# A change to a kernel

A Trainium2 kernel in raw Bass. Each change is traced through the code before it is run; then its result is given, and at the end why.

## The inputs

The reference program's inputs, by name, type and shape:

~~~text
x: float32 [32, 64, 512]
ctx_4096: float32 [32, 64, 512]
mask_1x1xSxS2_ff0: float32 [1, 1, 64, 64]
g_xattn: float32 [1]
g_ffn: float32 [1]
L0_xattn_Wq: float32 [4096, 512]
L0_xattn_Wk: float32 [1024, 512]
L0_xattn_Wv: float32 [1024, 512]
L0_xattn_Wo: float32 [512, 4096]
L0_xattn_q_norm_w: float32 [128]
L0_xattn_k_norm_w: float32 [128]
L0_ffn_gate_w: float32 [16, 512]
L0_ffn_w_gate_up: float32 [16, 256, 512]
L0_ffn_w_down: float32 [16, 512, 128]
L0_ffn_shared_w_gate_up: float32 [1024, 512]
L0_ffn_shared_w_down: float32 [512, 512]
~~~

## The kernel

This version passes the check below. Parts that the changes do not touch are left out, as marked.

~~~python
from contextlib import ExitStack
import numpy as np
import concourse.bass as bass
from concourse import mybir
F32 = mybir.dt.float32
F32R = mybir.dt.float32r
BF16 = mybir.dt.bfloat16
I32 = mybir.dt.int32
U32 = mybir.dt.uint32
ALU = mybir.AluOpType
ACT = mybir.ActivationFunctionType
AX = mybir.AxisListType.X
P = 128
B, S, D = 32, 64, 512
T = B * S
KD = D // P
H, KVH, HD = 32, 8, 128
HG = H // KVH
NT = T // P
CT = 2 * P
NC = T // CT
CB = CT // S
STEPS = KVH * NC
E, EI = 16, 128
SI = 512
NB = (2 * T + E * (P - 1)) // P
PAIRS = (NB - 3) // 2
YT = 8
EPS = 1e-5
LN2_GROUPS = ((0, 4), (4, 8), (8, 14), (14, 16))
PLACE = (2, 1, 3, 0)
KV_PIECES = ((0, 1024), (1024, 2048), (2048, 4096), (4096, 6144), (6144, 8192))
def build(nc, x, ctxT, wk, wv, w_att, w_shd, mask, g_x, g_f, q_w, k_w, gate, w_gu, w_dn, out):
# ... lines 34 to 45 stand in the diff
        def sem(name):
            return ctx.enter_context(nc.semaphore(name))
        ident = sb("ident", [P, P])
        mhalf = sb("mhalf", [P, 16])
        maskb = sb("maskb", [P, S])
        gcol = sb("gcol", [P, 2])
        tg = sb("tg", [P, 2])
        qkw = sb("qkw", [P, 2])
        wqk = sb("wqk", [P, 1])
        tri = sb("tri", [P, P])
        trib = sb("trib", [P, P], BF16)
        onesb = sb("onesb", [P, P], BF16)
        ones = sb("ones", [P, E])
        iota_e = sb("iota_e", [P, E])
# ... lines 60 to 65 stand in the diff
            hT = sb("hT", [P, NC, 2, KD, CT], F32R, a)
        with ExitStack() as a:
            act_hl = sb("act_hl", [P, 4, 4, 2, 512], F32R, a)
        with ExitStack() as a:
            sb("below_h2_first", [P, 4096], F32, a)
            h2_first = sb("h2_first", [P, 4, D], F32, a)
        wgu = sb("wgu", [P, E, KD * 2 * EI])
        with ExitStack() as a:
            W = [[sb(f"w{p}{'hl'[q]}", [P, 4096], F32R, a) for q in range(2)] for p in range(2)]
        with ExitStack() as a:
# ... lines 76 to 79 left out
            ye = [sb(f"ye{q}", [P, D], F32, a) for q in range(2)]
            dn_hi = sb("dn_hi", [P, 2048], F32R, a)
            with ExitStack() as b:
                dn_raw = sb("dn_raw", [P, 2048], F32, b)
            dn_lo = sb("dn_lo", [P, 2048], F32R, a)
# ... lines 85 to 87 left out
        with ExitStack() as a:
            sb("below_lgT", [P, 2 * 4096], F32, a)
            lgT = sb("lgT", [3 * E, T], F32, a)
        wpad = sb("wpad", [P, 4 * 4096])
        with ExitStack() as a:
# ... lines 93 to 102 left out
            xt = [sb(f"xt{q}", [P, D], F32, a) for q in range(2)]
            h1 = sb("h1", [P, D], F32, a)
# ... lines 105 to 124 left out
            sm = sb("sm", [P, 8], F32, a)
            rc = sb("rc", [P, 8], F32, a)
        with ExitStack() as a:
            h2 = [sb(f"h2{q}", [P, D], F32, a) for q in range(4)]
            ohr = sb("ohr", [P, 2, NT, P], BF16, a)
        with ExitStack() as a:
            sb("below_ohb", [P, 3 * T], F32, a)
            ohb = sb("ohb", [P, 2, NT, 2, NB], BF16, a)
            tokn = sb("tokn", [P, 2, NT], F32, a)
            tokp = sb("tokp", [P, 1], F32, a)
# ... lines 135 to 141 stand in the diff
        rsm = sb("rsm", [P, NT])
        rsr = sb("rsr", [P, NT])
        cw = sb("cw", [P, 2, NT])
        slf = sb("slf", [P, 2, NT])
        sli = sb("sli", [P, 2, NT], I32)
        nbk = sb("nbk", [P, E])
        endb = sb("endb", [P, E])
        stb = sb("stb", [P, E])
        slr = sb("slr", [P, 2, NT])
        slri = sb("slri", [P, 2, NT], I32)
        ebf = sb("ebf", [1, NB])
        ebi = sb("ebi", [1, NB], I32)
        ebw = sb("ebw", [1, NB], I32)
# ... lines 155 to 162 left out
        with ExitStack() as a:
            xg01 = [sb(f"xg{q}", [P, D], F32, a) for q in range(2)]
# ... lines 165 to 168 left out
        sgt = [sb(f"sgt{q}", [P, D]) for q in range(1)]
        aft = [sb(f"aft{q}", [P, D]) for q in range(1)]
# ... lines 171 to 174 left out
        setup_in, ident_ok, pool_const, const_act, const_dve = (
            sem("setup_in"), sem("ident_ok"), sem("pool_const"), sem("const_act"), sem("const_dve"))
        ctx_in, x_in, k_stored, v_stored = sem("ctx_in"), sem("x_in"), sem("k_stored"), sem("v_stored")
        kvw_in = [sem(f"kvw_in{q}") for q in range(len(KV_PIECES))]
        kvw_hi, kvw_lo, ctx_hi, ctx_lo = sem("kvw_hi"), sem("kvw_lo"), sem("ctx_hi"), sem("ctx_lo")
        k_done, k_sq, k_ss, k_var, k_rt, kn_done = (
            sem("k_done"), sem("k_sq"), sem("k_ss"), sem("k_var"), sem("k_rt"), sem("kn_done"))
        v_done, v_evac, kT_done, kT_evac = sem("v_done"), sem("v_evac"), sem("kT_done"), sem("kT_evac")
        ln_st, ln_mv, ln_var, ln_rt, h_done, hT_done, hT_hi, hT_lo = (
            sem("ln_st"), sem("ln_mv"), sem("ln_var"), sem("ln_rt"), sem("h_done"), sem("hT_done"),
            sem("hT_hi"), sem("hT_lo"))
        w0_in, w_hi, w_lo, acc_zero = sem("w0_in"), sem("w_hi"), sem("w_lo"), sem("acc_zero")
        wr_in, kt_in, vt_in = sem("wr_in"), sem("kt_in"), sem("vt_in")
        q_done, q_copy, q_sq, ss_done, q_var, q_rt = (
            sem("q_done"), sem("q_copy"), sem("q_sq"), sem("ss_done"), sem("q_var"), sem("q_rt"))
        s_done, s_scaled, s_masked, s_max, s_sub, s_exp, s_sum, s_rcp, p_ready = (
            sem("s_done"), sem("s_scaled"), sem("s_masked"), sem("s_max"), sem("s_sub"), sem("s_exp"),
            sem("s_sum"), sem("s_rcp"), sem("p_ready"))
        ss_turned, v_split, pT_hi = sem("ss_turned"), sem("v_split"), sem("pT_hi")
        pT_done, pT_evac, pv_done, a_hi, a_lo, o_done, acc_done = (
            sem("pT_done"), sem("pT_evac"), sem("pv_done"), sem("a_hi"), sem("a_lo"), sem("o_done"),
            sem("acc_done"))
        x3_in, x1_done, st_done, mv_done, var3, rt3, nb_ok, h2_done, h2_act, h2_stored, h2T_done, h2T_hi, h2T_lo = (
            [sem("x3_in0"), sem("x3_in1")], sem("x1_done"), sem("st_done"), sem("mv_done"), sem("var3"), sem("rt3"),
            sem("nb_ok"), sem("h2_done"), sem("h2_act"), [sem(f"h2_stored{q}") for q in range(4)], sem("h2T_done"), sem("h2T_hi"), sem("h2T_lo"))
        shd_in, shd_hi, shd_lo = sem("shd_in"), sem("shd_hi"), sem("shd_lo")
        g_in, g_hi_ok, g_lo_ok, lg_done, lg_evac, lgt_done = (
            sem("g_in"), sem("g_hi_ok"), sem("g_lo_ok"), sem("lg_done"), sem("lg_evac"), sem("lgt_done"))
# ... lines 203 to 209 stand in the diff
        wgu_in, wgu_last, wdn_in = sem("wgu_in"), sem("wgu_last"), sem("wdn_in")
        xg_in, xgT_done, xgT_evac, eg_done, e_sil, e_act, eT_done, eT_evac, ed_done, ye_ok, y_st = (
            [sem(f"xg_in{q}") for q in range(3)], sem("xgT_done"), sem("xgT_evac"), sem("eg_done"),
# ... lines 213 to 219 stand in the diff
            return h2_first[:, n, :] if n < 4 else h2[n % 4][:]
        def group_of(n):
            return 1 + sum(n >= n1 for n0, n1 in LN2_GROUPS)
        def h2_ready(n):
            if n < 4:
                return h2_act, n + 1
# ... lines 226 to 232 stand in the diff
                if z == 3:
                    sp.dma_start(xt[0][:], x[0]).then_inc(x_in, 16)
                src = (wk, wv)[c0 // 4096][:, c0 % 4096:c0 % 4096 + c1 - c0]
                sp.dma_start(accf[:, c0:c1], src).then_inc(kvw_in[z], 16)
            sp.dma_start(qkw[:, 0:1], q_w).then_inc(setup_in, 16)
            sp.dma_start(qkw[:, 1:2], k_w).then_inc(setup_in, 16)
            for j, g in enumerate((g_x, g_f)):
                sp.dma_start(gcol[:, j:j + 1], g.to_broadcast([P, 1])).then_inc(setup_in, 16)
            for j in range(2):
                sp.dma_start(maskb[j * S:(j + 1) * S, :], mask).then_inc(setup_in, 16)
            for n in range(NT):
# ... lines 244 to 258 left out
                sp.dma_start(v_st[n // 2, n % 2], vo[:].rearrange("p (g t) -> p g t", g=KVH)).then_inc(v_stored, 16)
                sp.wait_ge(kT_evac, 2 * n + 4)
                sp.dma_start(k_st[n // 2, n % 2], ko[:]).then_inc(k_stored, 16)
            sp.wait_ge(v_stored, 16 * NT + 16)
            sp.wait_ge(k_stored, 16 * NT + 16)
# ... lines 264 to 284 left out
            with sp.Fori(0, (STEPS - NC) // 2) as d:
# ... lines 286 to 289 left out
            def store_h2(n):
                sp.wait_ge(*h2_ready(n))
                sp.dma_start(h2_t[n], h2_tile(n)).then_inc(h2_stored[n % 4], 16)
# ... lines 293 to 311 left out
            for q in range(4):
                sp.wait_ge(h2_stored[q], 16 * (NT // 4) + 16)
            def load_gate_up(c, done=wgu_in):
                sp.wait_ge(gu_done, 8 * c + 8)
                sp.dma_start(wgu[:, bass.ds(4 * c, 4), :],
                             w_gu[bass.ds(4 * c, 4)].rearrange("e p n -> p e n")).then_inc(done, 16)
            def load_down(e0):
                sp.dma_start(wdn[:, e0:e0 + 4, :], w_dn[e0:e0 + 4].rearrange("e p n -> p e n")).then_inc(wdn_in, 16)
            load_gate_up(0)
            sp.wait_ge(h2T_done, NT)
            load_down(0)
            load_down(8)
            load_gate_up(1)
            load_gate_up(2)
            sp.wait_ge(slot_ok, 1)
            sp.wait_ge(sidx_done, 1)
            load_down(4)
# ... lines 329 to 348 stand in the diff
        @block.gpsimd
        def _(pool):
            pool.memset(mhalf[:], -0.5).then_inc(pool_const, 1)
            pool.memset(ident[:], 0.0).then_inc(ident_ok, 1)
            pool.wait_ge(ident_ok, 1)
            pool.affine_select(out=ident[:], in_=ident[:], compare_op=ALU.not_equal, fill=1.0, base=0,
                               pattern=[[-1, P]], channel_multiplier=1).then_inc(ident_ok, 1)
            pool.memset(ones[:], 1.0).then_inc(pool_const, 1)
            pool.memset(onesb[:], 1.0).then_inc(pool_const, 1)
            pool.memset(tri[:], 1.0).then_inc(pool_const, 1)
            pool.wait_ge(pool_const, 4)
            pool.affine_select(out=tri[:], in_=tri[:], compare_op=ALU.is_gt, fill=0.0, base=0,
                               pattern=[[1, P]], channel_multiplier=-1).then_inc(pool_const, 1)
            pool.iota(iota_e[:], pattern=[[1, E]], base=0, channel_multiplier=0,
                      allow_small_or_imprecise_dtypes=True).then_inc(pool_const, 1)
            pool.iota(iota_b[:], pattern=[[P, NB]], base=0, channel_multiplier=0,
                      allow_small_or_imprecise_dtypes=True).then_inc(pool_const, 1)
            pool.wait_ge(pool_const, 7)
            with pool.Fori(0, NT) as n:
# ... lines 368 to 374 left out
            pool.wait_ge(v_stored, 16 * NT + 16)
            pool.wait_ge(k_stored, 16 * NT + 16)
# ... lines 377 to 382 left out
            def split_v(j):
                pool.wait_ge(vt_in, 16 * j + 16)
                pool.wait_ge(pv_done, 2 * j + 2)
                pool.sem_inc(pool_mark, 1)
                pool.tensor_copy(vhl[0][:], vt[:]).then_inc(v_split, 1)
                pool.wait_ge(v_split, 2 * j + 1)
                pool.tensor_tensor(vhl[1][:], vt[:], vhl[0][:], ALU.subtract).then_inc(v_split, 1)
# ... lines 390 to 394 left out
            def root_of_variance(z):
                n0, n1 = LN2_GROUPS[z]
                pool.wait_ge(var3, z + 1)
                pool.tensor_tensor(rs3[:, n0:n1], ve3[:, n0:n1], mhalf[:, 0:n1 - n0], ALU.pow).then_inc(rt3, 1)
            with pool.Fori(1, STEPS - 2) as j:
                inverse_root(j)
                split_v(j)
            root_of_variance(0)
            for j in (STEPS - 2, STEPS - 1):
                inverse_root(j)
                split_v(j)
# ... lines 406 to 438 stand in the diff
            return PS[2 + q][:, 0:2 * P].rearrange("p (m n) -> p m n", m=2)
        def pt_odd(x_, q):
            return pt[x_][:].rearrange("p (m q) n -> p m q n", q=2)[:, :, q, P:2 * P]
        def pT_even():
            return PS[6][:].rearrange("p (m n) -> p m n", m=4)
        def pt_even(x_):
            return pt[x_][:, :, 0:P]
        def split_product(pe, dst, l_hi, l_lo, r_hi, r_lo, first, last):
            pe.matmul(dst, l_hi, r_lo, start=first, stop=False)
# ... lines 448 to 450 left out
        def _(pe):
            pe.wait_ge(ident_ok, 2)
            pe.sem_inc(ss_done, 1)
            pe.sem_inc(pv_done, 2)
            def kv_half(j, cp, tt):
                for k in range(KD):
                    if j == 0 and k % 2 == 0:
                        pe.wait_ge(kvw_lo, k // 2 + 1)
                    w = slice((j % 2) * 2048 + k * 512, (j % 2) * 2048 + (k + 1) * 512)
                    ts = slice(tt * P, (tt + 1) * P)
# ... lines 461 to 463 left out
            with pe.Fori(0, NC // 2) as m:
# ... lines 465 to 490 left out
            def q_head(h, hp, pair, w, ks=range(KD)):
                for k in ks:
                    c0 = k * 512 + (2 * hp + h) * P
                    hc = [hT[:, bass.ds(2 * pair, 2), x_, k, :] for x_ in range(2)]
# ... lines 495 to 529 left out
            def probs_v(r, part):
# ... lines 531 to 533 left out
                for bp in range(2):
# ... lines 535 to 537 left out
                    for z, (v_part, p_part) in enumerate(((0, 1), (1, 0), (0, 0))):
                        for b2 in range(2):
                            rows = slice(b2 * S, (b2 + 1) * S)
# ... lines 541 to 549 left out
            def gate_up_half(c, it, u, ks=range(KD)):
                for k in ks:
                    c0 = k * 2 * SI + u * SI + it * P
                    mm = split_product(pe, PS[2 * (it % 2) + u][:], W[0][0][:, c0:c0 + P],
                                       W[0][1][:, c0:c0 + P], hT[:, bass.ds(2 * c, 2), 0, k, :],
                                       hT[:, bass.ds(2 * c, 2), 1, k, :], k == 0, k == KD - 1)
# ... lines 556 to 567 left out
            def step(d, odd, pair_q, w_q, w_before, w_o, q_ready=None, o_ready=None, first=False,
# ... lines 569 to 581 left out
                if not first:
# ... lines 583 to 586 left out
                if first:
# ... lines 588 to 598 left out
                if first:
# ... lines 600 to 608 left out
            def group(d0, p, first=False, last=False):
                i0 = 2 * d0
                step(d0, 0, 0, W[p], W[1 - p], W[1 - p], first=first)
                step(d0, 1, 1, W[p], W[1 - p], W[p], o_ready=i0 + 8)
                with pe.Fori(0, NC // 2 - 2) as t:
# ... lines 614 to 618 left out
            group(0, 0, first=True)
            with pe.Fori(0, KVH // 2 - 1) as gg:
# ... lines 621 to 671 left out
            def down(c, it, tl):
                c0, ts = it * 512, slice(tl * P, (tl + 1) * P)
                return split_product(pe, PS[4 * (c % 2) + tl][:], act_hl[:, c, it, 0, ts], act_hl[:, c, it, 1, ts],
                                     dn_hi[:, c0:c0 + 512], dn_lo[:, c0:c0 + 512], it == 0, it == 3)
            def down_by_slice(c):
                for it in range(4):
                    pe.wait_ge(act_lo, 4 * c + it + 1)
                    for tl in range(4):
                        if it == 0 and c >= 2:
                            pe.wait_ge(sh_done, 4 * (c - 2) + tl + 1)
# ... lines 682 to 684 left out
            def down_by_tile(c):
                pe.wait_ge(act_lo, 4 * c + 4)
                for tl in range(4):
                    pe.wait_ge(sh_done, 4 * (c - 2) + tl + 1)
# ... lines 689 to 723 left out
            pe.wait_ge(ohb_ok, 1)
            for s in range(2):
                pe.wait_ge(ohr_ok, s + 1)
                for n in range(NT):
                    mm = pe.matmul(PS[7][:, 0:2 * NB], ohr[:, s, n, :], ohb[:, s, n].rearrange("p v b -> p (v b)"),
                                   start=(s == 0 and n == 0), stop=(s == 1 and n == NT - 1))
            mm.then_inc(sidx_done, 1)
# ... lines 731 to 737 left out
            def expert_gate_up(b, q, e, ks):
                for k in ks:
                    mm = pe.matmul(PS[2 + q][:, 0:2 * EI], xgT[q][:, k, :],
                                   wgu[:, bass.ds(e, 1), k * 2 * EI:(k + 1) * 2 * EI].rearrange("p a n -> p (a n)"),
# ... lines 742 to 744 left out
            def expert_of(b, early=False):
                e = pe.value_load(ebi[0:1, bass.ds(b, 1)], min_val=0, max_val=E - 1)
                if early:
                    return e, pe.value_load(ebw[0:1, bass.ds(b, 1)], min_val=16, max_val=32)
                return e
            def expert_down(b, q):
                e = expert_of(b)
                pe.wait_ge(eT_evac, b + 1)
                pe.wait_ge(ye_ok, b + 1)
                pe.matmul(PS[5 + q][:], acteT[:], wdn[:, bass.ds(e, 1), :].rearrange("p a n -> p (a n)"),
# ... lines 755 to 763 left out
            pe.wait_ge(wgu_last, loads0)
# ... lines 765 to 768 left out
            def expert_step(b, six, j, early=False):
                q = j % 2
                if not isinstance(b, int) or b + 2 < NB:
                    expert_T(b + 2, 2 * six, j + 2)
                e = expert_of(b + 1, early)
                if early:
                    e, loads = e
                    pe.wait_ge(wgu_last, loads)
# ... lines 777 to 783 left out
                expert_step(b, 0, b, early=True)
            pe.wait_ge(wgu_last, 32)
            for b in range(2, 6):
                expert_step(b, 0, b)
            with pe.Fori(1, NB // 6) as six:
                for j in range(6):
                    expert_step(6 * six + j, six, j)
            for b in range(NB - NB % 6, NB - 1):
                expert_step(b, b // 6, b % 6)
# ... lines 793 to 799 stand in the diff
            pe.wait_ge(sidx_ok, 1)
            down_by_slice(1)
            down_by_slice(2)
            down_by_tile(3)
        @block.scalar
        def _(act):
            act.sem_inc(v_evac, 2)
            act.sem_inc(kT_evac, 2)
            act.sem_inc(a_hi, 4)
            act.wait_ge(ctx_in, 16)
            act.copy(c_hi[0][:], craw[:]).then_inc(ctx_hi, 1)
            for z, (c0, c1) in enumerate(KV_PIECES):
# ... lines 812 to 819 left out
            def kv_tile(c, n, cp, tt, n_last=False):
# ... lines 821 to 831 left out
                act.wait_ge(v_stored, 16 * n + 16)
# ... lines 833 to 836 left out
                act.copy(hT[:, bass.ds(c, 1), 0, :, tt * P:(tt + 1) * P].rearrange("p a k t -> p (a k) t"),
                         PS[6][:].rearrange("p (k t) -> p k t", k=KD)).then_inc(hT_hi, 1)
                act.wait_ge(k_stored, 16 * n + 16)
                for j in range(2):
                    act.wait_ge(kT_done, 2 * n + 1 + j)
                    act.activation(ko[:, 4 * j:4 * j + 4, :].rearrange("p g t -> p (g t)"), PS[4 + j][:],
                                   ACT.Copy, scale=wqk[:, 0:1]).then_inc(kT_evac, 1)
            with act.Fori(0, NC // 2 - 1) as m:
# ... lines 845 to 849 left out
            act.wait_ge(v_stored, 16 * NT + 16)
            act.wait_ge(k_stored, 16 * NT + 16)
# ... lines 852 to 883 left out
            def split_slice(i, w, sl):
                act.wait_ge(wr_in, 16 * i + 16)
                act.copy(w[0][:, bass.ds(sl * 512, 512)] if not isinstance(sl, int) else
                         w[0][:, sl * 512:(sl + 1) * 512], wraw[:]).then_inc(w_hi, 1)
            def act_step(d, odd, w, sl, first=False):
# ... lines 889 to 898 left out
                if not first:
# ... lines 900 to 903 left out
            def act_group(d0, p, t0=0):
                with act.Fori(t0, NC // 2) as t:
                    for odd in range(2):
                        act_step(d0 + t, odd, W[1 - p], 2 * t + odd)
            act_step(0, 0, W[1], 0, first=True)
            act_step(0, 1, W[1], 1)
            act_group(0, 0, 1)
            with act.Fori(0, KVH // 2 - 1) as gg:
# ... lines 912 to 916 left out
            def normalise(n):
                act.wait_ge(nb_ok, group_of(n))
                act.wait_ge(rt3, group_of(n))
                if n >= 8:
                    act.wait_ge(h2_stored[n % 4], 16 * (n // 4) + 16)
                act.activation(h2_tile(n), acc[:, n, :], ACT.Identity, bias=nb3[:, n:n + 1],
                               scale=rs3[:, n:n + 1]).then_inc(h2_act, 1)
# ... lines 924 to 975 left out
            for q in range(4):
                act.wait_ge(h2_stored[q], 32)
# ... lines 978 to 1008 left out
            def act_block(b, q):
                if not isinstance(b, int) or b + 2 < NB:
                    act.wait_ge(eg_done, b + 1)
                    xT_out(b + 2, q)
                act.wait_ge(e_act, b + 1)
                silu(b + 1, 1 - q)
            with act.Fori(0, PAIRS) as m:
                for q in range(2):
                    act_block(2 * m + q, q)
            act_block(NB - 3, 0)
            act_block(NB - 2, 1)
            act.wait_ge(eg_done, NB)
# ... lines 1021 to 1026 stand in the diff
            dve.sem_inc(a_lo, 4)
            dve.sem_inc(acc_done, 2)
            dve.sem_inc(act_f, 2)
            dve.sem_inc(ye_ok, 2)
            dve.wait_ge(ctx_hi, 1)
            dve.tensor_tensor(c_lo[0][:], craw[:], c_hi[0][:], ALU.subtract).then_inc(ctx_lo, 1)
            for z, (c0, c1) in enumerate(KV_PIECES):
                dve.wait_ge(kvw_hi, z + 1)
                cs = slice(c0 % 4096, c0 % 4096 + c1 - c0)
                dve.tensor_tensor(W[c0 // 4096][1][:, cs], accf[:, c0:c1], W[c0 // 4096][0][:, cs],
                                  ALU.subtract).then_inc(kvw_lo, 1)
            dve.wait_ge(setup_in, 96)
            dve.tensor_tensor(wqk[:], qkw[:, 0:1], qkw[:, 1:2], ALU.mult).then_inc(const_dve, 1)
            def rest_first(slices):
                for z in slices:
                    dve.wait_ge(w_hi, z + 1)
                    cs = slice(z * 512, (z + 1) * 512)
                    dve.tensor_tensor(W[0][1][:, cs], accf[:, cs], W[0][0][:, cs], ALU.subtract).then_inc(w_lo, 1)
            def kv_tile(c, n, cp, tt, n_last=False):
# ... lines 1046 to 1048 left out
                dve.sem_inc(dve_mark, 1)
                dve.bn_aggr(mv1[:], st1[:]).then_inc(ln_mv, 1)
                dve.wait_ge(ln_mv, n + 1)
                dve.tensor_scalar(ve1[:], mv1[:, 1:2], EPS, None, ALU.add).then_inc(ln_var, 1)
                if tt == 1:
                    dve.wait_ge(ctx_hi, c + 2)
                    dve.tensor_tensor(c_lo[1 - cp][:], craw[:], c_hi[1 - cp][:],
                                      ALU.subtract).then_inc(ctx_lo, 1)
                dve.wait_ge(ln_rt, n + 1)
                dve.tensor_scalar(h1[:], xt[tt][:], mv1[:, 0:1], rs1[:, 0:1], ALU.subtract,
                                  ALU.mult).then_inc(h_done, 1)
                dve.wait_ge(k_sq, 2 * n + 2)
                dve.tensor_reduce(kss[:], ksq[:].rearrange("p j g d -> p (j g) d"), AX,
                                  ALU.add).then_inc(k_ss, 1)
                dve.wait_ge(k_ss, n + 1)
                dve.tensor_scalar(kv_[:], kss[:], 1.0 / HD, EPS, ALU.mult, ALU.add).then_inc(k_var, 1)
                dve.wait_ge(k_rt, n + 1)
                for j in range(2):
                    dve.tensor_tensor(kn[:, 4 * j:4 * j + 4, :],
                                      PS[j][:].rearrange("p (g d) -> p g d", d=HD),
                                      kr[:, 4 * j:4 * j + 4].unsqueeze(2).to_broadcast([P, 4, HD]),
                                      ALU.mult).then_inc(kn_done, 1)
# ... lines 1071 to 1073 left out
                ts = slice(tt * P, (tt + 1) * P)
                dve.tensor_tensor(hT[:, bass.ds(c, 1), 1, :, ts].rearrange("p a k t -> p (a k) t"),
                                  PS[6][:].rearrange("p (k t) -> p k t", k=KD),
                                  hT[:, bass.ds(c, 1), 0, :, ts].rearrange("p a k t -> p (a k) t"),
                                  ALU.subtract).then_inc(hT_lo, 1)
            with dve.Fori(0, NC // 2 - 1) as m:
# ... lines 1080 to 1084 left out
            def add_out(count, bp, tile):
                dve.wait_ge(o_done, count)
                dst = accf[:, bass.ds(tile * D, D)] if not isinstance(tile, int) else \
                    accf[:, tile * D:(tile + 1) * D]
                dve.tensor_tensor(dst, PS[6 + bp][:], dst, ALU.add).then_inc(acc_done, 1)
            def a_rest(i, bp):
                for b2 in range(2):
                    dve.wait_ge(a_hi, 4 * i + 5 + 2 * bp + b2)
                    dve.tensor_tensor(al[:, bp, :, b2, :], pv_view(bp, b2), ah[:, bp, :, b2, :],
                                      ALU.subtract).then_inc(a_lo, 1)
            def softmax(j, *meanwhile):
# ... lines 1096 to 1099 left out
                dve.tensor_scalar(qv[:], sst[:, :, 0], HD * EPS, None, ALU.add).then_inc(q_var, 1)
# ... lines 1101 to 1106 left out
                dve.tensor_tensor(pb[:], PS[3][:].rearrange("p (b s) -> p b s", s=S), per_row(qr),
                                  ALU.mult).then_inc(s_scaled, 1)
                dve.wait_ge(s_scaled, j + 1)
                dve.tensor_tensor(pb[:], pb[:], maskb[:].unsqueeze(1).to_broadcast([P, 8, S]),
                                  ALU.add).then_inc(s_masked, 1)
# ... lines 1112 to 1114 left out
                for hp in range(2):
                    dve.tensor_tensor(half(pb, hp), half(pb, hp), half_row(mx, hp), ALU.subtract).then_inc(s_sub, 1)
# ... lines 1117 to 1119 left out
                dve.tensor_reduce(sm[:], pb[:], AX, ALU.add).then_inc(s_sum, 1)
# ... lines 1121 to 1123 left out
                for hp in range(2):
                    dve.tensor_tensor(half(pb, hp), half(pb, hp), half_row(rc, hp), ALU.mult).then_inc(p_ready, 1)
            def probs_lo(i, odd):
                if odd:
                    for q in range(2):
                        dve.wait_ge(pT_hi, 2 * i + 1 + q)
                        dve.tensor_tensor(pt_odd(1, q), pT_odd(q), pt_odd(0, q), ALU.subtract).then_inc(pT_evac, 1)
                else:
                    dve.wait_ge(pT_hi, 2 * i + 2)
                    dve.tensor_tensor(pt_even(1), pT_even(), pt_even(0), ALU.subtract).then_inc(pT_evac, 2)
            def slice_lo(i, w, sl):
                dve.wait_ge(w_hi, i + 9)
                ws = bass.ds(sl * 512, 512) if not isinstance(sl, int) else slice(sl * 512, (sl + 1) * 512)
                dve.tensor_tensor(w[1][:, ws], wraw[:], w[0][:, ws], ALU.subtract).then_inc(w_lo, 1)
            def residual(n, b):
                row = acc[:, n, :] if isinstance(n, int) else acc[:, bass.ds(n, 1), :].rearrange("p a d -> p (a d)")
                st = st3[:, n, :] if isinstance(n, int) else st3[:, bass.ds(n, 1), :].rearrange("p a d -> p (a d)")
                dve.wait_ge(x3_in[b], 8 * (n - b) + 16)
                dve.scalar_tensor_tensor(out=row, in0=row, scalar=tg[:, 0:1], in1=xt3[b][:],
                                         op0=ALU.mult, op1=ALU.add).then_inc(x1_done, 1)
                dve.wait_ge(x1_done, n + 1)
                dve.bn_stats(st, row).then_inc(st_done, 1)
            def dve_step(d, odd, w, sl, tile_before, tile, complete=(None, None), first=False):
# ... lines 1147 to 1150 left out
                if not first:
# ... lines 1152 to 1154 left out
                def while_root():
                    if not first:
                        add_out(2 * i - 1, 1, tile_before)
                        a_rest(i - 1, 1)
                def while_exp():
                    if not first:
# ... lines 1161 to 1163 left out
            dve.wait_ge(v_stored, 16 * NT + 16)
            dve.wait_ge(k_stored, 16 * NT + 16)
# ... lines 1166 to 1170 left out
            def group(d0, p, first=False):
                dve_step(d0, 0, W[1 - p], 0, NT - 3, NT - 2, first=first)
                dve_step(d0, 1, W[1 - p], 1, NT - 1, 0)
                with dve.Fori(0, NC // 2 - 1) as t:
                    dve_step(d0 + 1 + t, 0, W[1 - p], 2 * t + 2, 4 * t + 1, 4 * t + 2)
                    dve_step(d0 + 1 + t, 1, W[1 - p], 2 * t + 3, 4 * t + 3, 4 * t + 4)
            group(0, 0, first=True)
            with dve.Fori(0, KVH // 2 - 1) as gg:
# ... lines 1179 to 1182 left out
            dve.tensor_tensor(g_hl[:, :, 2 * E:3 * E], graw[:].rearrange("p (k e) -> p k e", k=KD), g_hl[:, :, 0:E],
                              ALU.subtract).then_inc(g_lo_ok, 1)
# ... lines 1185 to 1191 left out
            def statistics(z):
                n0, n1 = LN2_GROUPS[z]
                for n in range(n0, n1):
# ... lines 1195 to 1197 left out
                dve.tensor_scalar(ve3[:, n0:n1], mv3[:, n0:n1, 1], EPS, None, ALU.add).then_inc(var3, 1)
            def normalise(n):
                dve.wait_ge(rt3, group_of(n))
                if n >= 8:
                    dve.wait_ge(h2_stored[n % 4], 16 * (n // 4) + 16)
                dve.tensor_scalar(h2_tile(n), acc[:, n, :], mv3[:, n, 0:1], rs3[:, n:n + 1], ALU.subtract,
                                  ALU.mult).then_inc(h2_done, 1)
            def shift(z):
                ts = slice(*LN2_GROUPS[z])
                dve.wait_ge(rt3, z + 1)
                dve.scalar_tensor_tensor(out=nb3[:, ts], in0=mv3[:, ts, 0], scalar=-1.0, in1=rs3[:, ts],
                                         op0=ALU.mult, op1=ALU.mult).then_inc(nb_ok, 1)
            def h2T_rest(n, bank):
                dve.wait_ge(h2T_hi, n + 1)
                part = [hT[:, n // 2, x_, :, (n % 2) * P:(n % 2 + 1) * P] for x_ in range(2)]
                dve.tensor_tensor(part[1], PS[bank][:].rearrange("p (k t) -> p k t", k=KD), part[0],
                                  ALU.subtract).then_inc(h2T_lo, 1)
            def shared_in(c, it):
                dve.wait_ge(sil, 4 * c + it + 1)
                dve.wait_ge(gu_done, 8 * c + 2 * it + 2)
                cs = slice(it * 512, (it + 1) * 512)
                gate = sgt[0][:] if c else pb[:].rearrange("p b s -> p (b s)")
                dve.tensor_tensor(act_raw[:, PLACE[c], cs], PS[2 * (it % 2) + 1][:], gate, ALU.mult).then_inc(act_f, 1)
# ... lines 1221 to 1301 left out
            def link(ins):
                links[0] += 1
                ins.then_inc(rt_dve, 1)
                dve.wait_ge(rt_dve, links[0])
# ... lines 1306 to 1308 left out
            for z in range(2):
                part = ra[:, 8 * z:8 * z + 8, :]
                both = PS[4 + z][:, 0:8 * 3 * E].rearrange("p (n e) -> p n e", e=3 * E)
                link(dve.tensor_copy(part, both[:, :, 2 * E:3 * E]))
                link(dve.tensor_tensor(part, both[:, :, 0:E], part, ALU.add))
            link(dve.tensor_reduce(rsm[:], ra[:], AX, ALU.max))
            dve.tensor_tensor(ra[:], ra[:], over_e(rsm[:]), ALU.subtract).then_inc(rt_sub, 1)
            dve.wait_ge(rt_exp, 1)
            link(dve.tensor_reduce(rsm[:], rb[:], AX, ALU.add))
            link(dve.reciprocal(rsr[:], rsm[:]))
            link(dve.tensor_tensor(rb[:], rb[:], over_e(rsr[:]), ALU.mult))
# ... lines 1320 to 1324 left out
            link(dve.tensor_tensor(rsm[:], m8[:, :, 0], m8[:, :, 1], ALU.add))
            link(dve.reciprocal(rsr[:], rsm[:]))
            link(dve.tensor_tensor(cw[:, 0, :], m8[:, :, 0], rsr[:], ALU.mult))
            link(dve.tensor_tensor(cw[:, 1, :], m8[:, :, 1], rsr[:], ALU.mult))
            link(dve.tensor_scalar(cw[:], cw[:], tg[:, 1:2], None, ALU.mult))
            dve.wait_ge(st_done, 2 * NT)
            for s, oh in enumerate((oh1, oh2)):
                link(dve.tensor_copy(slf[:, s, :], i8[:, :, s]))
                link(dve.tensor_tensor(oh[:], over_n(iota_e[:]), over_e(slf[:, s, :]), ALU.is_equal))
            dve.tensor_tensor(rab[:], oh1[:], oh2[:], ALU.add).then_inc(rank_in, 1)
# ... lines 1335 to 1337 left out
            dve.tensor_scalar(stb[:], PS[7][:, 0:E], 1.0 / P, None, ALU.mult).then_inc(rank_out, 1)
            shared_in(1, 3)
            dve.wait_ge(rank_out, 2)
            link(dve.tensor_tensor(rb[:], over_e(stb[:]), over_n(iota_e[:]), ALU.is_gt))
            link(dve.tensor_reduce(nbk[:], rb[:], AX, ALU.add))
            link(dve.tensor_tensor_scan(endb[:], ones[:, 0:E], nbk[:], 0.0, ALU.mult, ALU.add))
            link(dve.tensor_tensor(stb[:], endb[:], nbk[:], ALU.subtract))
            link(dve.tensor_scalar(stb[:], stb[:], float(P), None, ALU.mult))
            link(dve.tensor_tensor(ra[:], ra[:], over_n(stb[:]), ALU.add))
            for s, oh in enumerate((oh1, oh2)):
                link(dve.tensor_tensor(rb[:], oh[:], ra[:], ALU.mult))
                link(dve.tensor_reduce(slf[:, s, :], rb[:], AX, ALU.add))
            link(dve.tensor_copy(sli[:], slf[:]))
# ... lines 1351 to 1357 stand in the diff
                                   ALU.is_equal))
            shared_in(2, 0)
            link(dve.tensor_tensor(ohb[:, :, :, 0, :], ohb[:, :, :, 1, :], by_block(tokn), ALU.mult))
            dve.tensor_scalar(ohb[:, :, :, 1, :], ohb[:, :, :, 1, :], tokp[:, 0:1], None, ALU.mult).then_inc(ohb_ok, 1)
            for s in range(2):
                dve.tensor_tensor(ohr[:, s], iota_r[:].unsqueeze(1).to_broadcast([P, NT, P]),
                                  slr[:, s, :].unsqueeze(2).to_broadcast([P, NT, P]),
                                  ALU.is_equal).then_inc(ohr_ok, 1)
                shared_in(2, 1 + s)
            link(dve.tensor_scalar(endb[:], endb[:], float(P), None, ALU.mult))
            link(dve.tensor_tensor(ebt[:], endb[0:1, :].unsqueeze(1).to_broadcast([1, NB, E]),
                                   iota_b[0:1, :].unsqueeze(2).to_broadcast([1, NB, E]), ALU.is_le))
            link(dve.tensor_reduce(ebf[:], ebt[:], AX, ALU.add))
            link(dve.tensor_scalar(ebf[:], ebf[:], float(E - 1), None, ALU.min))
            link(dve.tensor_copy(ebi[:], ebf[:]))
            link(dve.tensor_scalar(ebf[:], ebf[:], float(3 * E // 4), 16.0, ALU.is_ge, ALU.mult))
            link(dve.tensor_scalar(ebf[:], ebf[:], 16.0, None, ALU.add))
            dve.tensor_copy(ebw[:], ebf[:]).then_inc(slot_ok, 1)
# ... lines 1376 to 1397 stand in the diff
                dve_block(b, b % 2)
            def act_rest(c):
                for it in range(4):
                    k = 4 * c + it
# ... lines 1402 to 1445 stand in the diff
    from concourse.bass_utils import run_bass_kernel_spmd
    a = {k: np.asarray(v) for k, v in inputs.items()}
    pt = np.ascontiguousarray
    def by_k(w):
        return w.reshape(w.shape[0], KD, P).transpose(2, 1, 0)
    def halves(w):
        return pt(by_k(w).reshape(P, KD, 2, 512).transpose(0, 2, 1, 3).reshape(P, 4096))
    wq = a["L0_xattn_Wq"].reshape(KVH, HG * HD, KD, P).transpose(0, 3, 2, 1).reshape(KVH, P, 2048)
    wo = a["L0_xattn_Wo"].reshape(D, KVH, HG, HD).transpose(1, 3, 2, 0).reshape(KVH, P, 2048)
    shared = by_k(a["L0_ffn_shared_w_gate_up"]).reshape(1, P, 4096)
    w_att = np.concatenate([np.concatenate([wq, wo], axis=2), shared], axis=0)
    w_att = w_att.reshape(KVH + 1, P, NC, 512).transpose(0, 2, 1, 3).reshape(-1, P, 512)
    arrays = {
        "x": pt(a["x"].reshape(NT, P, D)),
# ... lines 1460 to 1463 left out
        "w_shd": pt(a["L0_ffn_shared_w_down"].reshape(D, SI // P, P).transpose(2, 1, 0).reshape(P, 2048)),
# ... lines 1465 to 1474 left out
    aps = {k: nc.dram_tensor(f"in_{k}", v.shape, mybir.dt.from_np(v.dtype), kind="ExternalInput").ap()
           for k, v in arrays.items()}
    out = nc.dram_tensor("out_0", (NT, P, D), F32, kind="ExternalOutput").ap()
    build(nc, **aps, out=out)
    r = run_bass_kernel_spmd(nc, [{f"in_{k}": v for k, v in arrays.items()}], core_ids=[0])
    return np.asarray(r.results[0]["out_0"]).reshape(B, S, D)
~~~

## The check

Each version is built for the chip and then run in the instruction-level simulator with its race detector on. The run must end, and the outputs must be finite and agree with the reference within bounds. A version can fail by a data race, a semaphore race, a deadlock, NaN or inf, wrong values, a read of memory that it has not written, or a refusal by the build. The simulator fills memory that was never written with NaN and refuses most reads of bytes that still belong to an earlier tile. The race detector takes semaphore waits and drains, with what follows from them, as order. Queue order serves between TensorE's matmuls and transposes, except in the row-tile case below; on another engine it does not order a compute instruction's write after an earlier compute instruction's read, whatever the distance. It also counts as data races, when nothing orders them, two engines on one PSUM bank and 32-partition quadrant, reads included; two matmuls from different row tiles of one tiling mode into one bank and quadrant; and two Pool instructions in which different Q7 cores both read or both write the same 16 partitions, the cores being counted from each operand's start partition. A wait on an engine's compute instruction covers its earlier compute instructions. Most reads of SBUF or PSUM bytes last written under another tensor's name are refused, padding included.

## Change 1, to the kernel above

~~~diff
--- before.py
+++ after.py
@@ -34,12 +34,12 @@
     kbuf = nc.dram_tensor("kbuf", [STEPS, P, CT], F32, kind="Internal").ap()
     vbuf = nc.dram_tensor("vbuf", [STEPS, P, CT], F32, kind="Internal").ap()
     h2buf = nc.dram_tensor("h2buf", [T, D], F32, kind="Internal").ap()
-    ybuf = nc.dram_tensor("ybuf", [NB * P, D], F32, kind="Internal").ap()
+    ybuf = nc.dram_tensor("ybuf", [2 * T + P, D], F32, kind="Internal").ap()
     k_pair = kbuf.rearrange("(d c) p n -> d p c n", c=2)
     k_st = kbuf.rearrange("(g c) p (b t) -> c b p g t", g=KVH, b=2)
     v_st = vbuf.rearrange("(g c) p (b t) -> c b p g t", g=KVH, b=2)
     h2_t = h2buf.rearrange("(n p) d -> n p d", p=P)
-    y_t = ybuf.rearrange("(n p) d -> n p d", p=P)
+    y_t = ybuf[0:2 * T].rearrange("(s n p) d -> n p s d", s=2, p=P)
     with ExitStack() as ctx:
         def sb(name, shape, dt=F32, stack=ctx):
             return stack.enter_context(nc.sbuf_tensor(name, shape, dt))
@@ -60,6 +60,8 @@
         iota_b = sb("iota_b", [P, NB])
         sidx = sb("sidx", [P, NB], I32)
         sidf = sb("sidf", [P, 2 * NB])
+        didx = sb("didx", [P, NB], I32)
+        spare = sb("spare", [P, 1])
         acc = sb("acc", [P, NT, D])
         accf = acc[:].rearrange("p n d -> p (n d)")
         with ExitStack() as a:
@@ -135,7 +137,7 @@
             iota_r = sb("iota_r", [P, P], F32, a)
             ebt = sb("ebt", [1, NB, E], BF16, a)
         with ExitStack() as a:
-            y = [[sb(f"y{s}{q}", [P, D], F32, a) for q in range(YT)] for s in range(2)]
+            y = [sb(f"y{q}", [P, 2, D], F32, a) for q in range(YT)]
         wdn = sb("wdn", [P, E, D])
         m8 = sb("m8", [P, NT, 8])
         i8 = sb("i8", [P, NT, 8], U32)
@@ -203,7 +205,8 @@
         tri_ok, rank_out = sem("tri_ok"), sem("rank_out")
         rt_sub, rt_exp, rt_dve, rank_in, rank_done, slot_ok = (
             sem("rt_sub"), sem("rt_exp"), sem("rt_dve"), sem("rank_in"), sem("rank_done"), sem("slot_ok"))
-        iota_ok, ohb_ok, ohr_ok, sidx_done, sidx_ok = sem("iota_ok"), sem("ohb_ok"), sem("ohr_ok"), sem("sidx_done"), sem("sidx_ok")
+        iota_ok, ohb_ok, ohr_ok, sidx_done, sidx_ok, didx_ok = (
+            sem("iota_ok"), sem("ohb_ok"), sem("ohr_ok"), sem("sidx_done"), sem("sidx_ok"), sem("didx_ok"))
         gu_done, sil, act_f, act_hi, act_lo, dn_done, sh_done = (
             sem("gu_done"), sem("sil"), sem("act_f"), sem("act_hi"), sem("act_lo"), sem("dn_done"),
             sem("sh_done"))
@@ -213,7 +216,8 @@
             sem("e_sil"), sem("e_act"), sem("eT_done"), sem("eT_evac"), sem("ed_done"), sem("ye_ok"),
             [sem("y_st0"), sem("y_st1")])
         y_in, add1, add2, out_st = (
-            [[sem(f"y{s}_in{q}") for q in range(YT)] for s in range(2)], sem("add1"), sem("add2"), sem("out_st"))
+            [sem(f"y_in{q}") for q in range(YT)], sem("add1"), sem("add2"), sem("out_st"))
+        y_scaled = sem("y_scaled")
         dve_mark, pool_mark = sem("dve_mark"), sem("pool_mark")
         block = ctx.enter_context(nc.Block())
         def h2_tile(n):
@@ -226,7 +230,7 @@
             return (h2_done, 1 + (n - 5) // 2) if n % 2 else (h2_act, 5 + (n - 4) // 2)
         @block.sync
         def _(sp):
-            for s in (v_stored, k_stored, *y_st, *h2_stored, wgu_last):
+            for s in (v_stored, k_stored, *h2_stored, wgu_last):
                 sp.sem_inc(s, 16)
             sp.dma_start(craw[:], ctxT[0]).then_inc(ctx_in, 16)
             for z, (c0, c1) in enumerate(KV_PIECES):
@@ -329,20 +333,24 @@
             load_down(12)
             load_gate_up(3, done=wgu_last)
             sp.dma_start(dn_raw[:], w_shd).then_inc(shd_in, 16)
-            def store_block(b, q):
-                sp.wait_ge(ye_ok, b + 3)
-                sp.dma_start(y_t[b], ye[q][:]).then_inc(y_st[q], 16)
-            with sp.Fori(0, NB // 2) as m:
-                for q in range(2):
-                    store_block(2 * m + q, q)
-            store_block(NB - 1, 0)
-            for n in range(NT):
-                if n < 12:
-                    sp.wait_ge(sh_done, n + 1)
-                sp.wait_ge(add2, n + 1)
-                if n >= 12:
-                    sp.wait_ge(sh_done, n + 1)
+            def load_y(n):
+                if n >= YT:
+                    sp.wait_ge(add2, n - YT + 1)
+                sp.dma_start(y[n % YT][:], y_t[n]).then_inc(y_in[n % YT], 16)
+            def store_out(n):
+                sp.wait_ge(sh_done, n + 1)
                 sp.dma_start(out[n], acc[:, n, :]).then_inc(out_st, 16)
+            sp.wait_ge(y_st[0], 16 * (NB // 2) + 16)
+            sp.wait_ge(y_st[1], 16 * (NB // 2))
+            for n in range(YT):
+                load_y(n)
+            for z in range(2):
+                for n in range(4 * z, 4 * z + 4):
+                    load_y(YT + n)
+                for n in range(4 * z, 4 * z + 4):
+                    store_out(n)
+            for n in range(8, NT):
+                store_out(n)
             sp.wait_ge(out_st, 16 * NT)
             sp.wait_ge(wdn_in, 64)
             sp.wait_ge(wgu_last, 32)
@@ -406,33 +414,46 @@
             for z in range(1, len(LN2_GROUPS)):
                 root_of_variance(z)
             pool.wait_ge(rank_in, 1)
-            pool.iota(tokp[:], pattern=[[0, 1]], base=0, channel_multiplier=1,
+            pool.iota(tokp[:], pattern=[[0, 1]], base=1, channel_multiplier=1,
                       allow_small_or_imprecise_dtypes=True).then_inc(iota_ok, 1)
             pool.iota(iota_r[:], pattern=[[1, P]], base=0, channel_multiplier=0,
                       allow_small_or_imprecise_dtypes=True).then_inc(iota_ok, 1)
-            pool.iota(tokn[:], pattern=[[0, 2], [P, NT]], base=0, channel_multiplier=0,
+            pool.iota(tokn[:], pattern=[[T, 2], [P, NT]], base=0, channel_multiplier=0,
+                      allow_small_or_imprecise_dtypes=True).then_inc(iota_ok, 1)
+            pool.iota(spare[:], pattern=[[0, 1]], base=2 * T + 1, channel_multiplier=1,
                       allow_small_or_imprecise_dtypes=True).then_inc(iota_ok, 1)
             pool.wait_ge(sidx_ok, 1)
             for q in range(4):
                 pool.wait_ge(h2_stored[q], 16 * (NT // 4) + 16)
-            for b in range(NB):
+            def gather(b):
                 if b >= 3:
                     pool.wait_ge(xgT_done, b - 2)
                 pool.indirect_dma_start(xg[b % 3][:], None, h2buf,
                                         bass.IndirectOffsetOnAxis(sidx[:, b:b + 1], 0)).then_inc(xg_in[b % 3], 16)
-            pool.wait_ge(shd_in, 16)
-            pool.sem_inc(pool_mark, 1)
-            pool.tensor_copy(dn_hi[:], dn_raw[:]).then_inc(shd_hi, 1)
-            pool.wait_ge(shd_hi, 1)
-            pool.tensor_tensor(dn_lo[:], dn_raw[:], dn_hi[:], ALU.subtract).then_inc(shd_lo, 1)
-            pool.wait_ge(y_st[0], 16 * (NB // 2) + 32)
-            pool.wait_ge(y_st[1], 16 * (NB // 2) + 16)
+            def scatter(b):
+                pool.wait_ge(ye_ok, b + 3)
+                pool.indirect_dma_start(ybuf, bass.IndirectOffsetOnAxis(didx[:, b:b + 1], 0),
+                                        ye[b % 2][:], None).then_inc(y_st[b % 2], 16)
+            def split_down(z):
+                cs = slice(256 * z, 256 * z + 256)
+                pool.wait_ge(shd_in, 16)
+                pool.sem_inc(pool_mark, 1)
+                pool.tensor_copy(dn_hi[:, cs], dn_raw[:, cs]).then_inc(shd_hi, 1)
+                pool.wait_ge(shd_hi, z + 1)
+                pool.tensor_tensor(dn_lo[:, cs], dn_raw[:, cs], dn_hi[:, cs], ALU.subtract).then_inc(shd_lo, 1)
+            for b in range(6):
+                gather(b)
+            pool.wait_ge(didx_ok, 1)
+            for b in range(6, NB):
+                gather(b)
+                scatter(b - 6)
+                if b >= 16 and b % 4 == 0 and b < 48:
+                    split_down(b // 4 - 4)
+            for b in range(NB - 6, NB):
+                scatter(b)
             for n in range(NT):
-                if n >= YT:
-                    pool.wait_ge(add2, n - YT + 1)
-                for s in range(2):
-                    pool.indirect_dma_start(y[s][n % YT][:], None, ybuf,
-                                            bass.IndirectOffsetOnAxis(sli[:, s, n:n + 1], 0)).then_inc(y_in[s][n % YT], 16)
+                pool.wait_ge(y_scaled, n + 1)
+                pool.tensor_tensor(acc[:, n, :], y[n % YT][:, 0, :], acc[:, n, :], ALU.add).then_inc(add1, 1)
         def pv_view(bp, b2):
             return PS[4 + b2][:, bp * 256:(bp + 1) * 256].rearrange("p (h s) -> p h s", s=S)
         def pT_odd(q):
@@ -793,7 +814,7 @@
             pe.wait_ge(e_act, NB)
             pe.transpose(PS[4][:, 0:P], acte[:], ident[:]).then_inc(eT_done, 1)
             expert_down(NB - 1, 0)
-            pe.wait_ge(shd_lo, 1)
+            pe.wait_ge(shd_lo, 8)
             down_by_slice(0)
             pe.wait_ge(ye_ok, NB + 2)
             pe.wait_ge(eT_evac, NB)
@@ -1021,6 +1042,10 @@
             for c in range(4):
                 for it in range(4):
                     act.copy(act_hl[:, c, it, 0, :], act_raw[:, PLACE[c], it * 512:(it + 1) * 512]).then_inc(act_hi, 1)
+            for n in range(NT):
+                act.wait_ge(y_in[n % YT], 16 * (n // YT) + 16)
+                act.activation(y[n % YT][:, 0, :], y[n % YT][:, 0, :], ACT.Copy, scale=cw[:, 0, n:n + 1]).then_inc(
+                    y_scaled, 1)
         @block.vector
         def _(dve):
             dve.sem_inc(kn_done, 2)
@@ -1351,7 +1376,7 @@
             link(dve.tensor_scalar(slri[:], sli[:], P - 1, None, ALU.bitwise_and))
             link(dve.tensor_copy(slr[:], slri[:]))
             link(dve.tensor_tensor(slf[:], slf[:], slr[:], ALU.subtract))
-            dve.wait_ge(iota_ok, 3)
+            dve.wait_ge(iota_ok, 4)
             by_block = lambda t: t[:].unsqueeze(3).to_broadcast([P, 2, NT, NB])
             link(dve.tensor_tensor(ohb[:, :, :, 1, :],
                                    iota_b[:].unsqueeze(1).unsqueeze(1).to_broadcast([P, 2, NT, NB]), by_block(slf),
@@ -1376,22 +1401,32 @@
             shared_in(2, 3)
             dve.wait_ge(sidx_done, 1)
             link(dve.tensor_copy(sidf[:], PS[7][:, 0:2 * NB]))
-            dve.tensor_tensor(sidx[:], sidf[:, 0:NB], sidf[:, NB:2 * NB], ALU.add).then_inc(sidx_ok, 1)
+            placed, spared = sidf[:, 0:NB], sidf[:, NB:2 * NB]
+            link(dve.tensor_tensor(placed, placed, spared, ALU.add))
+            link(dve.tensor_scalar(didx[:], placed, -1.0, 0.0, ALU.add, ALU.max))
+            dve.tensor_scalar(sidx[:], didx[:], T - 1, None, ALU.bitwise_and).then_inc(sidx_ok, 1)
+            link(dve.tensor_scalar(spared, placed, 0.0, spare[:, 0:1], ALU.is_equal, ALU.mult))
+            dve.wait_ge(sidx_ok, 1)
+            dve.scalar_tensor_tensor(out=didx[:], in0=placed, scalar=-1.0, in1=spared, op0=ALU.add,
+                                     op1=ALU.add).then_inc(didx_ok, 1)
             for it in range(4):
                 shared_in(3, it)
             def gated(b, q):
                 dve.wait_ge(e_sil, b + 1)
                 dve.tensor_tensor(acte[:], PS[2 + q][:, EI:2 * EI], sge[:], ALU.mult).then_inc(e_act, 1)
             gated(0, 0)
-            def dve_block(b, q):
+            def dve_block(b, q, first=False):
                 dve.wait_ge(eT_done, b + 1)
                 dve.tensor_copy(acteT[:], PS[4][:, 0:P]).then_inc(eT_evac, 1)
                 if not isinstance(b, int) or b + 1 < NB:
                     gated(b + 1, 1 - q)
                 dve.wait_ge(ed_done, b + 1)
-                dve.wait_ge(y_st[q], 8 * (b - q) + 16)
+                if not first:
+                    dve.wait_ge(y_st[q], 8 * (b - q))
                 dve.tensor_copy(ye[q][:], PS[5 + q][:]).then_inc(ye_ok, 1)
-            with dve.Fori(0, PAIRS) as m:
+            for b in range(2):
+                dve_block(b, b, first=True)
+            with dve.Fori(1, PAIRS) as m:
                 for q in range(2):
                     dve_block(2 * m + q, q)
             for b in range(NB - 3, NB):
@@ -1402,44 +1437,26 @@
                     dve.wait_ge(act_hi, k + 1)
                     dve.tensor_tensor(act_hl[:, c, it, 1, :], act_raw[:, PLACE[c], it * 512:(it + 1) * 512],
                                       act_hl[:, c, it, 0, :], ALU.subtract).then_inc(act_lo, 1)
-            def combine(n, after_shared=False):
-                if after_shared:
-                    dve.wait_ge(sh_done, n + 1)
-                for s, added in enumerate((add1, add2)):
-                    if s == 1:
-                        dve.wait_ge(add1, n + 1)
-                    dve.wait_ge(y_in[s][n % YT], 16 * (n // YT) + 16)
-                    dve.scalar_tensor_tensor(out=acc[:, n, :], in0=y[s][n % YT][:], scalar=cw[:, s, n:n + 1],
-                                             in1=acc[:, n, :], op0=ALU.mult, op1=ALU.add).then_inc(added, 1)
-            def shared_out(n, after_combine=False):
-                if after_combine:
-                    dve.wait_ge(add2, n + 1)
+            def combine(n):
+                dve.wait_ge(add1, n + 1)
+                dve.scalar_tensor_tensor(out=acc[:, n, :], in0=y[n % YT][:, 1, :], scalar=cw[:, 1, n:n + 1],
+                                         in1=acc[:, n, :], op0=ALU.mult, op1=ALU.add).then_inc(add2, 1)
+            def shared_out(n):
+                dve.wait_ge(add2, n + 1)
                 dve.wait_ge(dn_done, n + 1)
                 dve.scalar_tensor_tensor(out=acc[:, n, :], in0=PS[4 * (n // 4 % 2) + n % 4][:], scalar=tg[:, 1:2],
                                          in1=acc[:, n, :], op0=ALU.mult, op1=ALU.add).then_inc(sh_done, 1)
-            act_rest(0)
-            act_rest(1)
-            combine(0)
-            combine(1)
-            for n in range(4):
-                shared_out(n, after_combine=n < 2)
-            combine(2, after_shared=True)
-            combine(3, after_shared=True)
-            act_rest(2)
-            combine(4)
-            for n in range(4, 8):
-                shared_out(n, after_combine=n < 5)
-            for n in range(5, 8):
-                combine(n, after_shared=True)
-            act_rest(3)
-            combine(8)
-            for n in range(8, 12):
-                shared_out(n, after_combine=n < 9)
-            for n in range(9, 12):
-                combine(n, after_shared=True)
-            for n in range(12, 16):
+            for c in range(4):
+                act_rest(c)
+            for n0 in (0, 4):
+                for n in range(n0, n0 + 4):
+                    combine(n)
+                for n in range(n0, n0 + 4):
+                    shared_out(n)
+            for n in range(8, 16):
                 combine(n)
-                shared_out(n, after_combine=True)
+            for n in range(8, 16):
+                shared_out(n)
 def kernel(**inputs):
     import numpy as np
     import concourse.bacc as bacc
~~~

### Trace

1. The diff, hunk by hunk.
 - ybuf grows to [2T+P, D] = 4224 rows; y_t becomes `(s n p) d -> n p s d` over rows 0..4095.
 - New SBUF: didx [P,47] I32 and spare [P,1], 192 bytes.
 - y becomes 8 tiles [P,2,D], 32768 bytes as before.
 - New semaphores: didx_ok, y_in[8], y_scaled. y_st loses its initial 16.
 - SP: store_block goes; load_y and store_out arrive.
 - Pool: iota bases change, spare is added, gathers interleave with scatters and eight split_down slices, then 16 adds into acc.
 - PE waits `shd_lo, 8`. ACT scales y[:,0,:].
 - DVE: new sidx/didx arithmetic, y_st waits shifted, and the tail reordered.

2. Constants: NT=16, NB=6128//128=47, PAIRS=22. A slot's value is tokn+tokp = s·2048+128n+p+1, or 0 if empty. Is it exact in BF16? tokn is k·128 with k≤31 and tokp ≤128, so both are. `placed-1` with max 0 gives didx; `& 2047` gives the token, and empty slots give 0. The gathers are right.

3. Then spared = (placed==0)·(4097+p), and didx = placed-1+spared. A full slot gives s·2048+token; an empty one gives 4096+p, at most 4223, inside ybuf. `dve.wait_ge(sidx_ok, 1)` orders the rewrite of didx after its read. spare is the fourth iota and `iota_ok, 4` covers it; it is a permanent tensor, so the later load of wdn does not overwrite it. The forms are legal: one immediate, one [P,1] scalar, all SBUF.

4. Does the Pool queue lock up? gather(6) needs xgT_done 4, i.e. block 3's transpose in PE step 1. Generally gather(b) needs PE step b-5, whose downs need at most ye_ok b-4, the copy of block b-7. That copy needs scatter b-9, issued in an earlier trip. At b=46 scatter(40) follows; scatters 41 to 46 then drain. `didx_ok` is raised before any DVE expert block. No cycle appears.

5. y_st counts. Copy of block 2 waits y_st[0]≥16, block 3 y_st[1]≥16, middle block 20 y_st[0]≥160, block 46 y_st[0]≥368 = 23 scatters (0..44). SP waits 384 for 24 even blocks and 368 for 23 odd ones. Each semaphore has one scatter in flight at a time, because copy b waits for scatter b-2. The counts close on `dve.wait_ge(y_st[q], 8 * (b - q))`.

6. split_down runs at b=16,20,...,44, z=0..7, covering 8·256=2048 columns. dn_lo reuses dn_raw's bytes, but each slice overwrites only the columns already copied, and `shd_hi, z + 1` comes between. Other slices remain under dn_raw's name. scatter(10), issued before the first slice, has waited for a DVE expert copy, so earlier PE reads of the old W are done. Closed.

7. y shares wdn's bytes. load_y(0) comes after every scatter finished, hence after every ye copy and every expert_down. load_y(8) waits add2≥1, and that combine follows add1 (Pool), y_scaled (ACT) and y_in. Load 15 waits add2≥8. DVE combines 0..3, shares 0..3, combines 4..7, shares 4..7, then 8..15; SP's loads for 8..15 precede only stores whose sh_done does not need them. PE's `sh_done, 4 * (c - 2) + tl + 1` is met by the same sequence. No deadlock.

8. ACT reads cw, written by DVE; y_in follows y_st, ye_ok and so the DVE write. `activation(... ACT.Copy, scale=[P,1])` is legal. Pool adds SBUF to SBUF, same start partition throughout. store_out after sh_done n+1 comes after add2 n+1, which DVE waited for. Closed.

9. Now scatter against scatter in DRAM. Each scatter names 128 distinct rows, so no duplicate inside one DMA. Across DMAs, can two name the same row? Real rows are unique, since each (s, token) has one slot. Empty slots of partition p always name row 4096+p, whatever the block. The padding mean is large: 16 experts share 4096 rows, so about 40 blocks are used and the trailing blocks up to 46 are wholly empty. Blocks 45 and 46 would both write rows 4096..4223 in full.

10. Is scatter(46) ordered after scatter(45)? Pool waits `ye_ok, b + 3` = 49, the copy of block 46. That copy waited y_st[0]≥368, so scatter 44 is done. DVE's earlier copy 45 waited y_st[1]≥352, so scatter 43 is done. Nothing before issue of 46 waits for y_st[1]=368. They sit on one Pool queue, but the Trainium skill's DMA page says two DMAs through the same engine are not ordered and only the completion semaphore orders them. Thus two writes to the same DRAM bytes are unordered. The same holds between 44 and 45.

11. Does it harm values? Rows 4096 and up are never read: y_t stops at row 4095. So it is no numerical fault, only a write against a write. A detector that records a scatter's destination as all of ybuf would report it already at scatters 0 and 1; one that records actual rows reports it once two neighbouring blocks hold empties at the same p. One that ignored indirect DRAM writes would not report it.

12. Weighing: indices, counts, aliasing and queue order close. The remaining fault is the shared spare rows of ybuf, written by neighbouring scatters on alternating semaphores with no wait between. The likely result is a reported data race in DRAM, with a pass as the alternative if those writes are not tracked.

Verdict before the run: it fails with a data race (chance of passing: 40 in 100).

### Result

The version failed with a data race.

~~~text
RaceCondition: Single-core race (core 0)
WRITE(ybuf) without proper synchronization with prior op WRITE(ybuf) that updates y_st1 to 304, but this WRITE only waited on y_st1 >= 288. Both are SDMA packets (numbered per (queue, engine) ring, over the whole run, in the order their producers registered them): prior is packet #81 on SWDGE queue 0 (qPoolDynamic) engine 0; current is packet #83 on SWDGE queue 0 (qPoolDynamic) engine 0: same ring (engine 0), but no packet from #81 up to (not including) #83 carries DMB or WB, and a bit on the later packet itself orders nothing before it. Remedy: DMB or WB on the earlier packet (or one between  [cut]
Prior Instruction I-927 :  PL DMACopy out=[dt.float32@ybuf_set:[[512, 4224], [1, 512]]] in=[dt.float32@ye1_set:[[512, 128], [1, 512]], dt.int32@didx_set+37:[[47, 128], [1, 1]], R[Pool_last_index_925]] queue=qPoolDynamic mode=Copy oob_is_err=True cce_op=AluOpType.bypass single_packet=False ant_dge_precooked=False  update:S[y_st1]+=16
Current Instruction I-935 :  PL DMACopy out=[dt.float32@ybuf_set:[[512, 4224], [1, 512]]] in=[dt.float32@ye0_set:[[512, 128], [1, 512]], dt.int32@didx_set+38:[[47, 128], [1, 1]], R[Pool_last_index_933]] queue=qPoolDynamic mode=Copy oob_is_err=True cce_op=AluOpType.bypass single_packet=False ant_dge_precooked=False  update:S[y_st0]+=16
~~~

## Trying a fix

Step 10 found this fault; the message shows it earlier, at scatters 37 and 38 (`didx` columns +37 and +38). Scatter 37 raises `y_st1` to 304; scatter 38 inherits only 288. `scatter` must wait for its predecessor's full count, so that shared spare rows stay safe.

~~~diff
--- before.py
+++ after.py
@@ -433,4 +433,6 @@
             def scatter(b):
                 pool.wait_ge(ye_ok, b + 3)
+                if b:
+                    pool.wait_ge(y_st[1 - b % 2], 16 * ((b + 1) // 2))
                 pool.indirect_dma_start(ybuf, bass.IndirectOffsetOnAxis(didx[:, b:b + 1], 0),
                                         ye[b % 2][:], None).then_inc(y_st[b % 2], 16)
~~~

The predecessors of scatter b on the other semaphore number `(b + 1) // 2`, so scatter 38 now waits for `y_st[1]` at 304 and scatter 46 for 368. Each awaited scatter was issued earlier on Pool, so no cycle arises, and the next increment follows the wait. The remaining risk is the tail from `load_y` to `store_out`, which the failed run may not have reached; its counts and aliasing close on the printed lines, so a pass is likely. Chance of passing: 85 in 100.

The patched version passed the check.

The run confirms that ordering each scatter after its predecessor removes the race; the patched version was not run on a chip. The patch cures it with more order than needed. The cause's "must wait for its predecessor's full count" is too strong: with the spare rows shared as here, an order between neighbouring scatters is needed only where neighbouring blocks both hold an empty slot at one partition, which the routing decides at run time. It gives up the overlap of neighbouring scatters throughout, including those writing disjoint rows. The try's claim that the tail's counts close on the printed lines goes too far: the PE lines that raise `dn_done`, for which `shared_out` waits, are left out.

## Why change 1 failed

The deciding rule, in the message and on the Trainium skill's DMA page, is that one ring does not order two DMAs' writes; the completion semaphore does. Before the change no such order was needed between neighbouring stores: SP wrote each block to its own rows through `y_t[b]`.

On a chip nothing is harmed: `y_t` reads only `ybuf[0:2 * T]`, so the clashing rows are discarded (not run).

The trace in hindsight. The forecast was right, and steps 9 and 10 decided it. Step 1 is wrong that `ybuf` grows: it shrinks from `NB * P` = 6016 rows to 4224. One sentence of step 7 is wrong as worded: SP's loads for 8..15 also precede stores 8..15, whose `sh_done` does need them. What rules out a deadlock there is that the only stores ahead of any load are 0..3, ahead of loads 12..15, and their `sh_done` does not need those loads. Step 9's "about 40 blocks are used" was an estimate; the first reported pair is 37 and 38. Step 11 left open how the detector records a scatter. It does track these writes, and reporting 37 and 38 rather than 0 and 1 fits actual rows rather than all of `ybuf`, though the message prints the whole tensor. Step 4 leans on PE expert lines partly left out, as does the claim in step 6 about earlier reads of the old weights. The patched version keeps the remaining code, so those closings stand in the simulator.

To carry over. When stores with fixed rows become indirect scatters with a dump area for empty slots, list which scatters can write the same rows, dump rows included, and find the completion wait that orders each such pair; here the alternating semaphores ordered a scatter only after the one two blocks before, and neighbours had no such wait.
